# A change to a kernel

A Trainium2 kernel in raw Bass. Each change is traced through the code before it is run; then its result is given, and at the end why.

## The inputs

The reference program's inputs, by name, type and shape:

~~~text
x: float32 [8, 512, 512]
ctx_1024: float32 [8, 77, 512]
mask_Bx1xSxS2_ik1: int32 [8, 1, 512, 77]
L0_xattn_Wv: float32 [32, 32]
L0_xattn_Wk: float32 [32, 32]
L0_xattn_Wq: float32 [32, 32]
L0_xattn_Wo: float32 [512, 512]
L0_xattn_bo: float32 [512]
L0_ffn_w1: float32 [2048, 512]
L0_ffn_conv_w: float32 [2048, 1, 3]
L0_ffn_conv_b: float32 [2048]
L0_ffn_w2: float32 [512, 2048]
L1_xattn_Wq: float32 [1024, 512]
L1_xattn_bq: float32 [1024]
L1_xattn_Wk: float32 [1024, 512]
L1_xattn_bk: float32 [1024]
L1_xattn_Wv: float32 [1024, 512]
L1_xattn_bv: float32 [1024]
L1_xattn_Wo: float32 [512, 1024]
L1_ffn_moe_router: float32 [512, 8]
L1_ffn_moe_w13: float32 [8, 512, 2048]
L1_ffn_moe_w2: float32 [8, 1024, 512]
~~~

## The kernel

This version passes the check below. Parts that the changes do not touch are left out, as marked.

~~~python
from contextlib import ExitStack
import numpy as np
import concourse.bass as bass
from concourse import mybir
F32 = mybir.dt.float32
BF16 = mybir.dt.bfloat16
I32 = mybir.dt.int32
U32 = mybir.dt.uint32
ALU = mybir.AluOpType
ACT = mybir.ActivationFunctionType
AX = mybir.AxisListType
P = 128
B, S, D = 8, 512, 512
KEYS = 77
H = 16
TPS = S // P
NT = B * TPS
KD = D // P
BK = B * KEYS
# ... lines 20 to 23 left out
class Chain:
    def __init__(self, engine, sem, base=0):
        self.engine, self.sem, self.base, self.n = engine, sem, base, 0
    def __call__(self, instruction):
        self.n += 1
        instruction.then_inc(self.sem, 1)
        self.engine.wait_ge(self.sem, self.base + self.n)
def at_least(engine, sem, value):
    if not (isinstance(value, int) and value <= 0):
        engine.wait_ge(sem, value)
class Core:
    def __init__(self, nc, stack):
        sb = lambda name, shape, dt: stack.enter_context(nc.sbuf_tensor(name, shape, dt))
# ... lines 37 to 46 left out
def norm_on_dve(nc, dve, core, chain, variance_ready, root_ready):
# ... lines 48 to 52 left out
    nc.vector.tensor_scalar(mean, mean, -0.5, None, ALU.mult)
    nc.vector.tensor_scalar(var, var, 1.0 / D, EPS, ALU.mult, ALU.add)
    chain(nc.vector.tensor_tensor(gap, gap, gap, ALU.mult))
    nc.vector.scalar_tensor_tensor(var, gap, 0.25, var, ALU.mult, ALU.add).then_inc(variance_ready, 1)
    dve.wait_ge(root_ready, 1)
    chain(nc.vector.reciprocal(core.rstd[:, :], root))
    chain(nc.vector.tensor_tensor(work, core.rstd[:, :], core.rstd[:, :], ALU.mult))
    chain(nc.vector.tensor_tensor(work, work, var, ALU.mult))
    chain(nc.vector.tensor_scalar(work, work, -0.5, 1.5, ALU.mult, ALU.add))
    chain(nc.vector.tensor_tensor(core.rstd[:, :], core.rstd[:, :], work, ALU.mult))
    chain(nc.vector.tensor_tensor(core.shift[:, :], mean, core.rstd[:, :], ALU.mult))
# ... lines 64 to 66 left out
def context(nc, core, x_in, w, keys_out, values_out, sorted_x):
# ... lines 68 to 70 left out
    CH = {0: D // P, 1: 2 * D // P}
    BANKS = 8
    with ExitStack() as stack:
        sb = lambda name, shape, dt=F32: stack.enter_context(nc.sbuf_tensor("c_" + name, shape, dt))
        sem = lambda name: stack.enter_context(nc.semaphore("c_" + name))
# ... lines 76 to 85 left out
        bk = sb("bk", [P, CH[1]])
        keys = {n: sb(f"keys{n}", [P, CH[n], BK]) for n in CH}
        values = {n: sb(f"values{n}", [KEYS, B, CH[n] * P]) for n in CH}
# ... lines 89 to 96 left out
        for n in (0, 1):
            for c in range(CH[n]):
                products += [("keys", n, c, 0, 512), ("keys", n, c, 512, BK)]
            for b in range(B):
                for lo in range(0, CH[n] * P, 512):
                    products.append(("values", n, b, lo, lo + 512))
        @block.sync
        def _(sp):
# ... lines 105 to 116 left out
            for u, (kind, n, i, lo, hi) in enumerate(products):
                if kind == "keys" and hi == BK:
                    sp.wait_ge(product_copied, u + 1)
                    sp.dma_start(keys_out[n][:, i * P:(i + 1) * P, :].rearrange("b p k -> p b k"),
                                 keys[n][:, i, :].rearrange("p (b k) -> p b k", b=B)).then_inc(stored, 16)
                    made += 1
                elif kind == "values" and i == B - 1 and hi == CH[n] * P:
# ... lines 124 to 130 left out
        def _(pool):
# ... lines 132 to 142 left out
            pool.dma_start(sorted_x.rearrange("(s p) d -> p s d", p=P),
                           zero_row[:, :].unsqueeze(1).broadcast_to([P, SLOTS, D])).then_inc(cleared, 16)
# ... lines 145 to 188 left out
        def _(dve):
# ... lines 190 to 194 left out
            for q in range(QUARTERS):
                dve.wait_ge(x_in_sb[q], 16)
                with dve.Fori(0, per) as i:
                    t = i + q * per
                    row_stats(nc, core, stats, core.x[:, t, :], Chain(dve, steps, 2 * t), t)
def attention(nc, core, layer, w):
    L0 = layer == 0
    CH = 4 if L0 else 8
    HPC = H // CH
    DH = P // HPC
    SCALE = float(1.0 / np.sqrt(np.float32(D if L0 else DH)))
    NQ = 0 if L0 else CH
# ... lines 207 to 209 left out
    with ExitStack() as stack:
        sb = lambda name, shape, dt=F32: stack.enter_context(nc.sbuf_tensor(n + name, shape, dt))
        pb = lambda name, shape, dt=F32: stack.enter_context(nc.psum_tensor(n + name, shape, dt))
        sem = lambda name: stack.enter_context(nc.semaphore(n + name))
        keys_bd = sb("keys_bd", [P, CH, HPC * KEYS])
        xn = sb("xn", [P, TPS, D])
        xn_t = sb("xn_t", [P, KD, S])
        query = xn_t if L0 else sb("query", [P, CH, S])
# ... lines 218 to 223 left out
        mixed_t = sb("mixed_t", [P, CH, S])
        wo = sb("wo", [P, CH, D])
# ... lines 226 to 231 left out
        else:
            wq = sb("wq", [P, KD, CH * P])
            biases = sb("biases", [P, 2, CH])
# ... lines 235 to 242 left out
        bias_made = sem("bias_made"); xn_made = sem("xn_made"); bo_added = sem("bo_added")
        front_ready = sem("front_ready"); front_copied = sem("front_copied")
        scores_ready = sem("scores_ready"); scores_read = sem("scores_read"); shifted = sem("shifted")
        if not L0:
            scores_read = shifted
        exp_done = sem("exp_done"); probs_ready = sem("probs_ready")
        flip_ready = sem("flip_ready"); flip_copied = sem("flip_copied")
        mixed_ready = sem("mixed_ready"); mixed_copied = sem("mixed_copied")
        out_ready = sem("out_ready"); out_added = sem("out_added"); x_stored = sem("x_stored")
        steps = sem("steps"); soft_steps = sem("soft_steps"); back_steps = sem("back_steps")
# ... lines 253 to 259 stand in the diff
        def _(sp):
            sp.wait_ge(zeroed, 2)
            if L0:
                sp.dma_start(bo[:, :], w["bo"].partition_broadcast(P)).then_inc(small_in, 16)
            else:
                for i, name in enumerate(("bq", "bv")):
                    sp.dma_start(biases[:, i, :], w[name]).then_inc(small_in, 16)
                sp.dma_start(wq[:, :, :], w["wq_t"].rearrange("(k p) n -> p k n", p=P)).then_inc(weights_in, 16)
            sp.dma_start(wo[:, :, :], w["wo_t"].rearrange("(k p) n -> p k n", p=P)).then_inc(weights_in, 16)
            def fetch(b):
                if L0:
                    at_least(sp, bias_made, b)
                    sp.dma_start(mask[:, :, :], w["mask"][b].rearrange("(t p) n -> p t n", p=P)
                                 ).then_inc(mask_in, 16)
                at_least(sp, scores_ready, 2 * TPS * b)
# ... lines 275 to 278 left out
                at_least(sp, mixed_ready, CH * b)
# ... lines 280 to 285 left out
            with sp.Fori(1, B) as b:
                fetch(b)
        @block.gpsimd
        def _(pool):
            nc.gpsimd.memset(keys_bd[:, :, :], 0.0).then_inc(zeroed, 1)
            nc.gpsimd.memset(values[:, :, :], 0.0).then_inc(zeroed, 1)
            if L0:
                pool.wait_ge(small_in, 16)
                with pool.Fori(0, NT) as t:
# ... lines 295 to 298 left out
        def _(pe):
            pe.wait_ge(weights_in, 16 if L0 else 32)
            def flip_quarter(t, i, q):
                pe.wait_ge(probs_ready, 2 * t + q // 2 + 1)
                at_least(pe, flip_copied, QT * t + q - 1)
# ... lines 304 to 308 left out
            def iteration(b, has_front, has_back):
                seen = FR * b
                done = b - 1
                def norm_flip(i):
                    pe.wait_ge(xn_made, TPS * b + i + 1)
                    at_least(pe, front_copied, seen + i)
                    for k in range(KD):
                        last = nc.tensor.transpose(front[:, k * P:(k + 1) * P], xn[:, i, k * P:(k + 1) * P],
                                                   core.ident[:, :])
                    last.then_inc(front_ready, 1)
                def mix(c):
# ... lines 320 to 328 stand in the diff
                                                start=(j == 0), stop=(j == HPC - 1))
                    last.then_inc(mixed_ready, 1)
                for i in range(TPS):
                    if has_front:
                        norm_flip(i)
                    if has_back and i < 2:
                        flip_quarter(TPS * b - 1, TPS - 1, 2 * i)
                        flip_quarter(TPS * b - 1, TPS - 1, 2 * i + 1)
                for c in range(CH):
                    if has_front and not L0:
# ... lines 339 to 348 left out
                for i in range(TPS):
                    if has_front:
                        t = TPS * b + i
                        for half in range(2):
                            at_least(pe, scores_read, 2 * t + half - 1)
                            for c in range(CH // 2):
                                cc = half * CH // 2 + c
# ... lines 356 to 362 left out
                    if has_back:
                        pe.wait_ge(mixed_copied, CH * b)
                        pe.wait_ge(out_added, TPS * done + i)
                        for c in range(CH):
                            last = nc.tensor.matmul(back[:, :], mixed_t[:, c, i * P:(i + 1) * P], wo[:, c, :],
                                                    start=(c == 0), stop=(c == CH - 1))
                        last.then_inc(out_ready, 1)
# ... lines 370 to 372 left out
            iterations(pe, iteration)
        @block.scalar
        def _(act):
# ... lines 376 to 378 left out
            def flip_copy(b, i, q):
                act.wait_ge(flip_ready, QT * (TPS * b + i) + q + 1)
                if i == 0 and q == 0:
                    at_least(act, mixed_ready, CH * b)
# ... lines 383 to 385 left out
            def iteration(b, has_front, has_back):
                seen = FR * b
                done = b - 1
                if has_front:
                    at_least(act, scores_ready, 2 * TPS * b)
                    if not L0:
                        at_least(act, front_ready, seen)
                for i in range(TPS):
                    if has_front:
                        act.wait_ge(front_ready, seen + i + 1)
                        nc.scalar.activation(xn_t[:, :, i * P:(i + 1) * P],
                                             front[:, :].rearrange("p (k n) -> p k n", k=KD), ACT.Copy
                                             ).then_inc(front_copied, 1)
                    if has_back and i < 2:
                        flip_copy(b - 1, TPS - 1, 2 * i)
                        flip_copy(b - 1, TPS - 1, 2 * i + 1)
                for c in range(CH):
                    if has_front and not L0:
                        act.wait_ge(front_ready, seen + TPS + c + 1)
# ... lines 405 to 413 stand in the diff
                    if has_front:
                        for half in range(2):
                            act.wait_ge(shifted, 2 * (TPS * b + i) + half + 1)
                            nc.scalar.activation(e[:, i % 2, half, :], e[:, i % 2, half, :], ACT.Exp, scale=SCALE
                                                 ).then_inc(exp_done, 1)
                    if has_back:
                        t = TPS * done + i
                        act.wait_ge(out_added, t + 1)
                        nc.scalar.activation(core.x[:, t, :], fresh[:, i % 2, :], ACT.Copy).then_inc(x_stored, 1)
                    if has_front and i > 0:
                        for q in range(QT):
                            flip_copy(b, i - 1, q)
            iterations(act, iteration)
        @block.vector
        def _(dve):
# ... lines 429 to 431 left out
            def iteration(b, has_front, has_back):
                done = b - 1
                if has_front:
                    if L0:
                        dve.wait_ge(mask_in, 16 * (b + 1))
                        at_least(dve, scores_read, 2 * TPS * b)
                        nc.vector.tensor_scalar(bias[:, :, :], mask[:, :, :], 0, MASKED, ALU.is_equal, ALU.mult
                                                ).then_inc(bias_made, 1)
                    at_least(dve, front_ready, FR * b)
                    for i in range(TPS):
                        t = TPS * b + i
                        nc.vector.tensor_scalar(xn[:, i, :], core.x[:, t, :], column(core.rstd, t),
                                                column(core.shift, t), ALU.mult, ALU.add).then_inc(xn_made, 1)
                    if L0:
                        dve.wait_ge(bias_made, b + 1)
                for i in range(TPS):
                    if has_front:
# ... lines 449 to 478 left out
                        for half in range(2):
                            now = e[:, i % 2, half, :]
                            dve.wait_ge(exp_done, 2 * t + half + 1)
                            soft(nc.vector.tensor_reduce(total[:, half, :], heads(now), AX.X, ALU.add))
                            soft(nc.vector.reciprocal(inverse[:, half, :], total[:, half, :]))
                            nc.vector.tensor_tensor(heads(now), heads(now),
                                                    inverse[:, half, :].unsqueeze(2).broadcast_to(
                                                        [P, HALF, KEYS]), ALU.mult).then_inc(probs_ready, 1)
                    if has_back:
                        t = TPS * done + i
# ... lines 489 to 495 stand in the diff
                        row_stats(nc, core, stats, fresh[:, i % 2, :], Chain(dve, back_steps, 2 * t), t)
            iterations(dve, iteration)
def ffn(nc, core, w):
    HID = 4 * D
    HC = HID // P
    FULL = 127.0
    SMALLEST = 1e-5
    with ExitStack() as stack:
        sb = lambda name, shape, dt=F32: stack.enter_context(nc.sbuf_tensor("f_" + name, shape, dt))
        pb = lambda name, shape, dt=F32: stack.enter_context(nc.psum_tensor("f_" + name, shape, dt))
        sem = lambda name: stack.enter_context(nc.semaphore("f_" + name))
# ... lines 507 to 545 left out
        front_ready = sem("front_ready"); front_copied = sem("front_copied")
        row_ready = sem("row_ready"); row_copied = sem("row_copied")
        product_ready = sem("product_ready"); scaled_down = sem("scaled_down")
        centre_made = sem("centre_made"); conv_made = sem("conv_made"); hidden_made = sem("hidden_made")
        tops_made = sem("tops_made"); tops_flipped = sem("tops_flipped"); wide2_made = sem("wide2_made")
        row2_ready = sem("row2_ready"); row2_copied = sem("row2_copied")
        scaled_up = sem("scaled_up"); rounded = sem("rounded")
        out_ready = sem("out_ready"); out_added = sem("out_added"); x_stored = sem("x_stored")
        steps = sem("steps"); norm_steps = sem("norm_steps"); conv_steps = sem("conv_steps")
        top_steps = sem("top_steps"); back_steps = sem("back_steps")
# ... lines 556 to 562 stand in the diff
        def _(sp):
            sp.dma_start(raw.rearrange("p (k n) -> p k n", k=KD), w["w1_t"].rearrange("(k p) n -> p k n", p=P)
                         ).then_inc(w1_in, 16)
            sp.dma_start(conv_w[:, :, :], w["conv_w"]).then_inc(small_in, 16)
            sp.dma_start(conv_b[:, :], w["conv_b"]).then_inc(small_in, 16)
            sp.wait_ge(weights_made, 1)
            sp.dma_start(raw.rearrange("p (k n) -> p k n", k=HC), w["w2_t"].rearrange("(k p) n -> p k n", p=P)
                         ).then_inc(w2_in, 16)
        @block.gpsimd
        def _(pool):
# ... lines 573 to 575 left out
            def iteration(b, has_front, has_back):
                if has_back:
                    pool.wait_ge(row2_copied, b)
                    for j in range(HC):
                        nc.gpsimd.tensor_tensor(hidden[:, j, :], hidden[:, j, :], up2_row[:, :], ALU.mult
                                                ).then_inc(scaled_up, 1)
            iterations(pool, iteration)
        @block.tensor
        def _(pe):
# ... lines 585 to 590 left out
            def iteration(b, has_front, has_back):
                done = b - 1
                if has_front:
                    for i in range(TPS):
                        pe.wait_ge(xq_made, TPS * b + i + 1)
                        at_least(pe, front_copied, TPS * b + i)
                        for k in range(KD):
                            last = nc.tensor.transpose(front[:, k * P:(k + 1) * P], xq[:, i, k * P:(k + 1) * P],
                                                       core.ident_bf[:, :])
                        last.then_inc(front_ready, 1)
                    pe.wait_ge(wide_made, TPS * (b + 1))
                    at_least(pe, row_copied, b)
                    for i in range(TPS):
                        last = nc.tensor.matmul(row[:, i * P:(i + 1) * P], down_wide[:, i, :], core.ident[:, :],
                                                start=True, stop=True)
                    last.then_inc(row_ready, 1)
                    pe.wait_ge(front_copied, TPS * (b + 1))
                    for j in range(HC):
                        at_least(pe, scaled_down, HC * b + j - 1)
                        for k in range(KD):
                            last = nc.tensor.matmul(product[j % 2][:, :], w1[:, k, j * P:(j + 1) * P],
                                                    xq_t[:, k, :], start=(k == 0), stop=(k == KD - 1))
                        last.then_inc(product_ready, 1)
# ... lines 614 to 620 stand in the diff
                        last.then_inc(out_ready, 1)
                if has_front:
                    pe.wait_ge(tops_made, b + 1)
                    at_least(pe, wide2_made, b)
                    for i in range(TPS):
                        last = nc.tensor.transpose(tops_t[:, i * P:(i + 1) * P], tops[:, i * P:(i + 1) * P],
                                                   core.ident[:, :])
                    last.then_inc(tops_flipped, 1)
                    pe.wait_ge(wide2_made, b + 1)
                    at_least(pe, row2_copied, b)
                    for i in range(TPS):
                        last = nc.tensor.matmul(row2[:, i * P:(i + 1) * P], up2_wide[:, i, :], core.ident[:, :],
                                                start=True, stop=True)
                    last.then_inc(row2_ready, 1)
            iterations(pe, iteration)
        @block.scalar
        def _(act):
# ... lines 638 to 640 left out
            def iteration(b, has_front, has_back):
                done = b - 1
                if has_front:
                    at_least(act, product_ready, HC * b)
                    for i in range(TPS):
                        act.wait_ge(front_ready, TPS * b + i + 1)
                        nc.scalar.activation(xq_t[:, :, i * P:(i + 1) * P],
                                             front[:, :].rearrange("p (k n) -> p k n", k=KD), ACT.Copy
                                             ).then_inc(front_copied, 1)
                    act.wait_ge(row_ready, b + 1)
                    at_least(act, scaled_down, HC * b)
                    nc.scalar.activation(down_row[:, :], row[:, :], ACT.Copy, scale=mean[:, 0:1]
                                         ).then_inc(row_copied, 1)
                    def centre(j):
                        act.wait_ge(scaled_down, HC * b + j + 1)
                        at_least(act, hidden_made, HC * b + j - 1)
                        nc.scalar.activation(y[:, j % 2, :], padded[:, j % 2, 1:S + 1], ACT.Identity,
                                             bias=conv_b[:, j:j + 1], scale=conv_w[:, j, 1:2]
                                             ).then_inc(centre_made, 1)
                    centre(0)
                    for j in range(HC):
                        if j + 1 < HC:
                            centre(j + 1)
                        act.wait_ge(conv_made, HC * b + j + 1)
                        if has_back:
                            act.wait_ge(rounded, HC * done + j + 1)
                        nc.scalar.activation(hidden[:, j, :], y[:, j % 2, :], ACT.Silu).then_inc(hidden_made, 1)
                if has_back:
                    for i in range(TPS):
                        t = TPS * done + i
                        act.wait_ge(out_added, t + 1)
                        nc.scalar.activation(core.x[:, t, :], fresh[:, i % 2, :], ACT.Copy).then_inc(x_stored, 1)
                if has_front:
                    act.wait_ge(row2_ready, b + 1)
                    at_least(act, scaled_up, HC * b)
                    nc.scalar.activation(up2_row[:, :], row2[:, :], ACT.Copy).then_inc(row2_copied, 1)
            iterations(act, iteration)
        @block.vector
        def _(dve):
            chain = Chain(dve, steps)
            norm_on_dve(nc, dve, core, chain, variance_ready, root_ready)
            for i, (arrived, weights) in enumerate(((w1_in, w1), (w2_in, w2))):
# ... lines 683 to 687 left out
                chain(nc.vector.tensor_scalar(mean[:, i:i + 1], row[:, i:i + 1], 1.0 / (D * HID), SMALLEST,
                                              ALU.mult, ALU.max))
                chain(nc.vector.reciprocal(inv_mean[:, i:i + 1], mean[:, i:i + 1]))
                chain(nc.vector.tensor_scalar(raw, raw, inv_mean[:, i:i + 1], MAGIC, ALU.mult, ALU.add))
# ... lines 692 to 694 left out
            def iteration(b, has_front, has_back):
                done = b - 1
                if has_front:
                    norm = Chain(dve, norm_steps, 6 * TPS * b)
                    at_least(dve, front_ready, TPS * b)
                    at_least(dve, row_ready, b)
                    for i in range(TPS):
                        t = TPS * b + i
                        one = slice(i, i + 1)
                        norm(nc.vector.tensor_scalar(xn[:, :], core.x[:, t, :], column(core.rstd, t),
                                                     column(core.shift, t), ALU.mult, ALU.add))
# ... lines 706 to 709 left out
                        norm(nc.vector.tensor_scalar(up[:, one], up[:, one], FULL, None, ALU.mult))
                        nc.vector.tensor_scalar(down_wide[:, i, :], top[:, one].broadcast_to([P, P]), 1.0 / FULL,
                                                None, ALU.mult).then_inc(wide_made, 1)
                        norm(nc.vector.tensor_scalar(xn[:, :], xn[:, :], up[:, one], MAGIC, ALU.mult, ALU.add))
# ... lines 714 to 717 left out
                def scale_down(j):
                    dve.wait_ge(product_ready, HC * b + j + 1)
                    at_least(dve, centre_made, HC * b + j - 1)
                    at_least(dve, conv_made, HC * b + j - 1)
                    nc.vector.tensor_tensor(padded[:, j % 2, 1:S + 1], product[j % 2][:, :], down_row[:, :],
                                            ALU.mult).then_inc(scaled_down, 1)
                if has_front:
                    scale_down(0)
                for j in range(HC):
                    if has_front and j + 1 < HC:
                        scale_down(j + 1)
# ... lines 729 to 735 stand in the diff
                        dve.wait_ge(centre_made, HC * b + j + 1)
                        conv = Chain(dve, conv_steps, HC * b + j)
                        conv(nc.vector.scalar_tensor_tensor(y[:, j % 2, :], padded[:, j % 2, 0:S],
                                                            conv_w[:, j, 0:1], y[:, j % 2, :], ALU.mult, ALU.add))
                        nc.vector.scalar_tensor_tensor(y[:, j % 2, :], padded[:, j % 2, 2:S + 2],
                                                       conv_w[:, j, 2:3], y[:, j % 2, :], ALU.mult, ALU.add
                                                       ).then_inc(conv_made, 1)
                if has_front:
                    dve.wait_ge(hidden_made, HC * (b + 1))
                    nc.vector.tensor_reduce(tops[:, :], hidden[:, :, :].rearrange("p c n -> p n c"), AX.X, ALU.max,
                                            apply_absolute_value=True).then_inc(tops_made, 1)
                if has_back:
# ... lines 748 to 754 stand in the diff
                        row_stats(nc, core, stats, fresh[:, i % 2, :], Chain(dve, back_steps, 2 * t), t)
                if has_front:
                    small = Chain(dve, top_steps, 5 * b)
                    dve.wait_ge(tops_flipped, b + 1)
                    at_least(dve, row2_ready, b)
                    small(nc.vector.tensor_reduce(top2[:, :], tops_t[:, :].rearrange("p (i n) -> p i n", i=TPS),
                                                  AX.X, ALU.max))
                    small(nc.vector.tensor_scalar(top2[:, :], top2[:, :], SMALLEST, None, ALU.max))
                    small(nc.vector.reciprocal(up2[:, :], top2[:, :]))
                    small(nc.vector.tensor_scalar(up2[:, :], up2[:, :], FULL, None, ALU.mult))
                    small(nc.vector.tensor_scalar(down2[:, :], top2[:, :], mean[:, 1:2], 1.0 / FULL,
                                                  ALU.mult, ALU.mult))
                    nc.vector.tensor_copy(up2_wide[:, :, :], up2[:, :].unsqueeze(2).broadcast_to([P, TPS, P])
                                          ).then_inc(wide2_made, 1)
            iterations(dve, iteration)
EXPERTS = 8
MID = 1024
MC = MID // P
SLOTS = (2 * B * S) // P + EXPERTS
ROWS = SLOTS * P
def routing(nc, core, plan, w, sorted_x):
    E = EXPERTS
    with ExitStack() as stack:
        sb = lambda name, shape, dt=F32: stack.enter_context(nc.sbuf_tensor("r_" + name, shape, dt))
        pb = lambda name, shape, dt=F32: stack.enter_context(nc.psum_tensor("r_" + name, shape, dt))
        sem = lambda name: stack.enter_context(nc.semaphore("r_" + name))
# ... lines 781 to 783 left out
        before = sb("before", [P, P])
# ... lines 785 to 788 left out
        slot_i = sb("slot_i", [P, SLOTS], I32)
        slot_f = sb("slot_f", [P, SLOTS])
        slot_e = sb("slot_e", [P, SLOTS])
# ... lines 792 to 802 left out
        ends = sb("ends", [P, 2, E])
# ... lines 804 to 810 left out
        xn_made = sem("xn_made"); flipped = sem("flipped"); copied = sem("copied"); logits_ready = sem("logits_ready")
# ... lines 812 to 819 left out
        def _(pool):
            nc.gpsimd.memset(ones[:, :], 1.0).then_inc(made, 1)
            nc.gpsimd.iota(order_i[:, :], pattern=[[-1, E]], base=E, channel_multiplier=0).then_inc(constants, 1)
            nc.gpsimd.iota(slot_i[:, :], pattern=[[1, SLOTS]], base=0, channel_multiplier=0).then_inc(constants, 1)
# ... lines 824 to 827 left out
            for t in range(NT):
                for c in range(2):
                    pool.indirect_dma_start(
                        out=sorted_x, out_offset=bass.IndirectOffsetOnAxis(ap=plan.rows[:, c, t:t + 1], axis=0),
# ... lines 832 to 834 left out
        def _(pe):
# ... lines 836 to 842 left out
            for t in range(NT):
# ... lines 844 to 849 left out
                last.then_inc(flipped, 1)
# ... lines 851 to 860 left out
        def _(act):
            norm_on_act(nc, act, core, variance_ready, root_ready)
            for t in range(NT):
                act.wait_ge(flipped, t + 1)
# ... lines 865 to 869 left out
            nc.scalar.activation(plan.weights[:, 1, :], gap[:, :], ACT.Exp).then_inc(exp_made, 1)
        @block.vector
        def _(dve):
            chain = Chain(dve, steps)
            norm_on_dve(nc, dve, core, chain, variance_ready, root_ready)
            for t in range(NT):
                nc.vector.tensor_scalar(xn[:, t, :], core.x[:, t, :], column(core.rstd, t), column(core.shift, t),
                                        ALU.mult, ALU.add).then_inc(xn_made, 1)
# ... lines 878 to 884 left out
            for c in range(2):
                chain(nc.vector.tensor_reduce(best[:, c, :], logits[:, :, :], AX.X, ALU.max))
                chain(nc.vector.tensor_tensor(mark[:, :, :], logits[:, :, :], wide(best[:, c, :]), ALU.is_equal))
                chain(nc.vector.tensor_tensor(mark[:, :, :], mark[:, :, :], orders, ALU.mult))
                chain(nc.vector.tensor_reduce(rank[:, :], mark[:, :, :], AX.X, ALU.max))
                chain(nc.vector.tensor_tensor(chosen[:, c, :, :], orders, wide(rank[:, :]), ALU.is_equal))
                if c == 0:
                    chain(nc.vector.scalar_tensor_tensor(logits[:, :, :], chosen[:, c, :, :], -3e38,
                                                         logits[:, :, :], ALU.mult, ALU.add))
# ... lines 894 to 897 left out
            chain(nc.vector.tensor_scalar(denominator[:, :], plan.weights[:, 1, :], 1.0, None, ALU.add))
            chain(nc.vector.reciprocal(plan.weights[:, 0, :], denominator[:, :]))
            chain(nc.vector.tensor_tensor(plan.weights[:, 1, :], plan.weights[:, 1, :], plan.weights[:, 0, :],
                                          ALU.mult))
# ... lines 902 to 911 left out
            chain(nc.vector.tensor_scalar(slots_of[:, :], count, P - 1.0, 1.0 / P, ALU.add, ALU.mult))
# ... lines 913 to 915 left out
            chain(nc.vector.tensor_copy(ends[:, 0, :], slots_of[:, :]))
            at, far = 0, 1
            while far < E:
                new = 1 - at
                nc.vector.tensor_copy(ends[:, new, 0:far], ends[:, at, 0:far])
                chain(nc.vector.tensor_tensor(ends[:, new, far:E], ends[:, at, far:E], ends[:, at, 0:E - far],
                                              ALU.add))
                at, far = new, 2 * far
            end = ends[:, at, :]
            chain(nc.vector.tensor_copy(plan.ends[:, :], end))
            chain(nc.vector.tensor_scalar(slot_e[:, :], slot_f[:, :], ends[:, at, 0:1], None, ALU.is_ge))
            for x in range(1, E - 1):
                chain(nc.vector.scalar_tensor_tensor(slot_e[:, :], slot_f[:, :], ends[:, at, x:x + 1],
                                                     slot_e[:, :], ALU.is_ge, ALU.add))
            chain(nc.vector.tensor_copy(plan.expert[:, :], slot_e[:, :]))
            chain(nc.vector.tensor_tensor(starts[:, :], end, slots_of[:, :], ALU.subtract))
            chain(nc.vector.tensor_tensor(place[:, :, :], prefix[:, now, :, :], tile_p[:, :, :], ALU.subtract))
            chain(nc.vector.tensor_tensor(place[:, :, :], place[:, :, :], above_p[:, :, :], ALU.add))
            chain(nc.vector.scalar_tensor_tensor(place[:, :, :], starts[:, :].unsqueeze(1).broadcast_to([P, NT, E]),
                                                 float(P), place[:, :, :], ALU.mult, ALU.add))
            for c in range(2):
                chain(nc.vector.tensor_tensor(mark[:, :, :], chosen[:, c, :, :], place[:, :, :], ALU.mult))
                chain(nc.vector.tensor_reduce(rows[:, c, :], mark[:, :, :], AX.X, ALU.add))
            nc.vector.tensor_copy(plan.rows[:, :, :], rows[:, :, :]).then_inc(rows_made, 1)
class Plan:
    def __init__(self, nc, stack):
        sb = lambda name, shape, dt: stack.enter_context(nc.sbuf_tensor(name, shape, dt))
        self.rows = sb("plan_rows", [P, 2, NT], U32)
        self.weights = sb("plan_weights", [P, 2, NT], F32)
        self.ends = sb("plan_ends", [P, EXPERTS], I32)
        self.expert = sb("plan_expert", [P, SLOTS], I32)
def experts(nc, core, plan, w, sorted_x, sorted_y):
    with ExitStack() as stack:
        sb = lambda name, shape, dt=F32: stack.enter_context(nc.sbuf_tensor("e_" + name, shape, dt))
        pb = lambda name, shape, dt=F32: stack.enter_context(nc.psum_tensor("e_" + name, shape, dt))
        sem = lambda name: stack.enter_context(nc.semaphore("e_" + name))
        w13 = sb("w13", [P, 2, KD, 2 * MID])
        w2 = sb("w2", [P, 2, MC, D])
        x_rows = sb("x_rows", [P, 2, D])
        x_t = sb("x_t", [P, 2, KD, P])
        gate = sb("gate", [P, 2, 512])
        mid = sb("mid", [P, 2, 512])
        mid_t = sb("mid_t", [P, MC, P])
        y_rows = sb("y_rows", [P, 2, D])
        token = sb("token", [1, 1])
        gate_up = [pb(f"gate_up{h}", [P, 2, 512]) for h in range(2)]
        flip = pb("flip", [P, 512])
        mid_flip = [pb(f"mid_flip{h}", [P, 512]) for h in range(2)]
        out = pb("out", [P, 512])
# ... lines 965 to 971 stand in the diff
        block = stack.enter_context(nc.Block("experts"))
        PAIRS = SLOTS // 2
        def slots(engine, slot):
            slot(0, 0, True, False)
            slot(1, 1, False, False)
            with engine.Fori(1, PAIRS - 1) as pair:
                slot(2 * pair, 0, False, False)
                slot(2 * pair + 1, 1, False, False)
            slot(SLOTS - 2, 0, False, False)
            slot(SLOTS - 1, 1, False, True)
# ... lines 982 to 998 stand in the diff
                return a[bass.ds(s * P, P), :] if not isinstance(s, int) else a[s * P:(s + 1) * P, :]
            for s in range(2):
                sp.dma_start(x_rows[:, s, :], slot_rows(sorted_x, s)).then_inc(x_in[s], 16)
            def slot(s, u, first, last):
                if not isinstance(s, int) or s + 2 < SLOTS:
                    sp.wait_ge(flipped, s + 1)
                    sp.dma_start(x_rows[:, u, :], slot_rows(sorted_x, s + 2)).then_inc(x_in[u], 16)
                sp.wait_ge(out_copied, s + 1)
                sp.dma_start(slot_rows(sorted_y, s), y_rows[:, u, :]).then_inc(y_out[u], 16)
            slots(sp, slot)
# ... lines 1009 to 1011 left out
        def _(pe):
            def flip_x(s, u):
                pe.wait_ge(x_in[u], 16 * (s // 2 + 1))
                at_least(pe, x_copied, s)
# ... lines 1016 to 1018 left out
                last.then_inc(flipped, 1)
            def half_products(s, u, half, expert):
                at_least(pe, mid_made, 2 * s + half - 1)
                for part in range(2):
                    for k in range(KD):
                        col = part * MID + half * 512
                        last = nc.tensor.matmul(gate_up[half][:, part, :], x_t[:, u, k, :],
                                                w13[:, bass.ds(expert % 2, 1), k, col:col + 512],
                                                start=(k == 0), stop=(k == KD - 1))
                last.then_inc(halves_ready, 1)
            def flip_mid(s, half):
                pe.wait_ge(mid_made, 2 * s + half + 1)
                at_least(pe, mid_copied, 2 * s + half - 1)
                for j in range(MC // 2):
                    last = nc.tensor.transpose(mid_flip[half][:, j * P:(j + 1) * P],
                                               mid[:, half, j * P:(j + 1) * P], core.ident[:, :])
                last.then_inc(mid_flipped, 1)
            def output(s, expert):
                pe.wait_ge(mid_copied, 2 * s + 2)
                at_least(pe, out_copied, s)
                for j in range(MC):
                    last = nc.tensor.matmul(out[:, :], mid_t[:, j, :], w2[:, bass.ds(expert % 2, 1), j, :],
                                            start=(j == 0), stop=(j == MC - 1))
                last.then_inc(out_ready, 1)
            def expert_of(s):
                return pe.value_load(plan.expert[0:1, bass.ds(s, 1)], min_val=0, max_val=EXPERTS - 1)
# ... lines 1045 to 1052 stand in the diff
                    flip_x(s + 1, 1 - u)
                if not first:
                    flip_mid(s - 1, 1)
                half_products(s, u, 1, expert)
                if not first:
                    output(s - 1, expert_of(s - 1))
                flip_mid(s, 0)
            slots(pe, slot)
            flip_mid(SLOTS - 1, 1)
            output(SLOTS - 1, expert_of(SLOTS - 1))
        @block.scalar
        def _(act):
            def x_copy(s, u):
                act.wait_ge(flipped, s + 1)
                at_least(act, halves_ready, 2 * s - 2)
                nc.scalar.activation(x_t[:, u, :, :], flip[:, :].rearrange("p (k n) -> p k n", k=KD), ACT.Copy
                                     ).then_inc(x_copied, 1)
            def gates(s, half):
                act.wait_ge(halves_ready, 2 * s + half + 1)
                at_least(act, mid_made, 2 * s + half - 1)
                nc.scalar.activation(gate[:, half, :], gate_up[half][:, 0, :], ACT.Silu).then_inc(gate_made, 1)
            def out_copy(s, u):
                act.wait_ge(out_ready, s + 1)
# ... lines 1076 to 1087 left out
            out_copy(SLOTS - 1, 1)
        @block.vector
        def _(dve):
            def multiply(s, half):
                dve.wait_ge(gate_made, 2 * s + half + 1)
                at_least(dve, mid_flipped, 2 * s + half - 1)
                nc.vector.tensor_tensor(mid[:, half, :], gate[:, half, :], gate_up[half][:, 1, :], ALU.mult
                                        ).then_inc(mid_made, 1)
            def mid_copy(s, half):
                dve.wait_ge(mid_flipped, 2 * s + half + 1)
                if half == 0:
                    at_least(dve, out_ready, s)
# ... lines 1100 to 1109 left out
            mid_copy(SLOTS - 1, 1)
def combine(nc, core, plan, sorted_y, out):
    BUFFERS = 4
    with ExitStack() as stack:
        sb = lambda name, shape, dt=F32: stack.enter_context(nc.sbuf_tensor("o_" + name, shape, dt))
        sem = lambda name: stack.enter_context(nc.semaphore("o_" + name))
# ... lines 1116 to 1120 left out
        def _(pool):
            for t in range(NT):
                if t >= BUFFERS:
                    pool.wait_ge(added, t - BUFFERS + 1)
                for c in range(2):
                    pool.indirect_dma_start(
                        out=y[:, t % BUFFERS, c, :], out_offset=None, in_=sorted_y,
                        in_offset=bass.IndirectOffsetOnAxis(ap=plan.rows[:, c, t:t + 1], axis=0)
                    ).then_inc(gathered[t % BUFFERS], 16)
        @block.vector
        def _(dve):
            for t in range(NT):
                dve.wait_ge(gathered[t % BUFFERS], 32 * (t // BUFFERS + 1))
                nc.vector.scalar_tensor_tensor(core.x[:, t, :], y[:, t % BUFFERS, 0, :], plan.weights[:, 0, t:t + 1],
                                               core.x[:, t, :], ALU.mult, ALU.add).then_inc(first_added, 1)
                dve.wait_ge(first_added, t + 1)
                nc.vector.scalar_tensor_tensor(core.x[:, t, :], y[:, t % BUFFERS, 1, :], plan.weights[:, 1, t:t + 1],
                                               core.x[:, t, :], ALU.mult, ALU.add).then_inc(added, 1)
# ... lines 1139 to 1148 left out
def program(nc, t):
    with ExitStack() as stack:
        core = Core(nc, stack)
        scratch = lambda name, shape, dt=F32: nc.dram_tensor(name, shape, dt).ap()
        keys = {n: scratch(f"keys{n}", [B, (1 + n) * D, KEYS]) for n in (0, 1)}
        values = {n: scratch(f"values{n}", [B, KEYS, (1 + n) * D]) for n in (0, 1)}
# ... lines 1155 to 1157 left out
        attention(nc, core, 0, dict(keys=keys[0], values=values[0], mask=t["mask"], wo_t=t["wo0_t"], bo=t["bo0"]))
        ffn(nc, core, t)
        attention(nc, core, 1, dict(keys=keys[1], values=values[1], wq_t=t["wq1_t"], wo_t=t["wo1_t"],
                                    bq=t["bq1"], bv=t["bv1"]))
        plan = Plan(nc, stack)
        routing(nc, core, plan, t, sorted_x)
        experts(nc, core, plan, t, sorted_x, sorted_y)
        combine(nc, core, plan, sorted_y, t["out"])
def layouts(i):
# ... lines 1167 to 1170 left out
    return {
        "x": c(a["x"].reshape(B * S, D)),
        "ctx_t": c(ctx.reshape(BK, D).T),
        "mask": c(a["mask_Bx1xSxS2_ik1"].reshape(B, S, KEYS)),
# ... lines 1175 to 1184 left out
def kernel(**inputs):
# ... lines 1186 to 1191 left out
    tensors["out"] = nc.dram_tensor("out", [B * S, D], F32, kind="ExternalOutput").ap()
    program(nc, tensors)
    done = run_bass_kernel_spmd(nc, [{"in_" + name: a for name, a in arrays.items()}], core_ids=[0])
    return np.asarray(done.results[0]["out"]).reshape(B, S, D)
~~~

## The check

Each version is built for the chip and then run in the instruction-level simulator with its race detector on. The run must end, and the outputs must be finite and agree with the reference within bounds. A version can fail by a data race, a semaphore race, a deadlock, NaN or inf, wrong values, a read of memory that it has not written, or a refusal by the build. The simulator fills memory that was never written with NaN and refuses most reads of bytes that still belong to an earlier tile. The race detector takes semaphore waits and drains, with what follows from them, as order. Queue order serves between TensorE's matmuls and transposes, except in the row-tile case below; on another engine it does not order a compute instruction's write after an earlier compute instruction's read, whatever the distance. It also counts as data races, when nothing orders them, two engines on one PSUM bank and 32-partition quadrant, reads included; two matmuls from different row tiles of one tiling mode into one bank and quadrant; and two Pool instructions in which different Q7 cores both read or both write the same 16 partitions, the cores being counted from each operand's start partition. A wait on an engine's compute instruction covers its earlier compute instructions. Most reads of SBUF or PSUM bytes last written under another tensor's name are refused, padding included.

## Change 1, to the kernel above

~~~diff
--- before.py
+++ after.py
@@ -253,7 +253,8 @@
         block = stack.enter_context(nc.Block(f"attention{layer}"))
         def iterations(engine, iteration):
             iteration(0, True, False)
-            with engine.Fori(1, B) as b:
+            iteration(1, True, True)
+            with engine.Fori(2, B) as b:
                 iteration(b, True, True)
             iteration(B, False, True)
         @block.sync
@@ -320,9 +321,9 @@
                     if c == 0:
                         pe.wait_ge(flip_copied, QT * TPS * b)
                         pe.wait_ge(values_in, 16 * HPC * b)
-                        pe.wait_ge(out_added, TPS * done)
+                        at_least(pe, out_added, TPS * done)
                     else:
-                        pe.wait_ge(mixed_copied, CH * done + c)
+                        at_least(pe, mixed_copied, CH * done + c)
                     for j in range(HPC):
                         last = nc.tensor.matmul(back[:, :], values[:, c * HPC + j, :],
                                                 probs_t[:, c * HPC + j, :],
@@ -405,9 +406,9 @@
                         nc.scalar.activation(query[:, c, :], front[:, :], ACT.Identity, bias=biases[:, 0, c:c + 1]
                                              ).then_inc(front_copied, 1)
                     if has_back:
-                        act.wait_ge(mixed_ready, CH * done + c + 1)
+                        at_least(act, mixed_ready, CH * done + c + 1)
                         if c == 0:
-                            act.wait_ge(out_ready, TPS * done)
+                            at_least(act, out_ready, TPS * done)
                         nc.scalar.activation(mixed_t[:, c, :], back[:, :], ACT.Identity,
                                              bias=0.0 if L0 else biases[:, 1, c:c + 1]).then_inc(mixed_copied, 1)
                 for i in range(TPS):
@@ -489,7 +490,7 @@
                         if L0:
                             dve.wait_ge(bo_added, t + 1)
                         dve.wait_ge(out_ready, t + 1)
-                        dve.wait_ge(x_stored, TPS * done if i < 2 else t - 1)
+                        at_least(dve, x_stored, TPS * done if i < 2 else t - 1)
                         nc.vector.tensor_tensor(fresh[:, i % 2, :], core.x[:, t, :], back[:, :], ALU.add
                                                 ).then_inc(out_added, 1)
                         dve.wait_ge(out_added, t + 1)
@@ -556,7 +557,8 @@
         block = stack.enter_context(nc.Block("ffn"))
         def iterations(engine, iteration):
             iteration(0, True, False)
-            with engine.Fori(1, B) as b:
+            iteration(1, True, True)
+            with engine.Fori(2, B) as b:
                 iteration(b, True, True)
             iteration(B, False, True)
         @block.sync
@@ -614,7 +616,7 @@
                 if has_back:
                     pe.wait_ge(rounded, HC * b)
                     for i in range(TPS):
-                        pe.wait_ge(out_added, TPS * done if i < 2 else TPS * done + i - 1)
+                        at_least(pe, out_added, TPS * done if i < 2 else TPS * done + i - 1)
                         for j in range(HC):
                             last = nc.tensor.matmul(out[i % 2][:, :], hq[:, j, i * P:(i + 1) * P], w2[:, j, :],
                                                     start=(j == 0), stop=(j == HC - 1))
@@ -729,7 +731,7 @@
                     if has_back:
                         dve.wait_ge(scaled_up, HC * done + j + 1)
                         if j == 0:
-                            dve.wait_ge(out_ready, TPS * done)
+                            at_least(dve, out_ready, TPS * done)
                         nc.vector.tensor_scalar(hq[:, j, :], hidden[:, j, :], MAGIC, MAGIC, ALU.add, ALU.subtract
                                                 ).then_inc(rounded, 1)
                     if has_front:
@@ -748,7 +750,7 @@
                     for i in range(TPS):
                         t = TPS * done + i
                         dve.wait_ge(out_ready, t + 1)
-                        dve.wait_ge(x_stored, TPS * done if i < 2 else t - 1)
+                        at_least(dve, x_stored, TPS * done if i < 2 else t - 1)
                         nc.vector.scalar_tensor_tensor(fresh[:, i % 2, :], out[i % 2][:, :], down2[:, i:i + 1],
                                                        core.x[:, t, :], ALU.mult, ALU.add).then_inc(out_added, 1)
                         dve.wait_ge(out_added, t + 1)
@@ -965,7 +967,7 @@
         w_in = [sem(f"w_in{i}") for i in range(2)]
         x_in = [sem(f"x_in{i}") for i in range(2)]
         y_out = [sem(f"y_out{i}") for i in range(2)]
-        place_free = sem("place_free"); flipped = sem("flipped"); x_copied = sem("x_copied")
+        place_free = sem("place_free"); experts_in = sem("experts_in"); flipped = sem("flipped"); x_copied = sem("x_copied")
         halves_ready = sem("halves_ready"); gate_made = sem("gate_made"); mid_made = sem("mid_made")
         mid_flipped = sem("mid_flipped"); mid_copied = sem("mid_copied")
         out_ready = sem("out_ready"); out_copied = sem("out_copied")
@@ -982,17 +984,27 @@
         @block.gpsimd
         def _(pool):
             nc.gpsimd.memset(token[:, :], 0.0).then_inc(place_free, 1)
-            pool.wait_ge(place_free, 1)
-            for x in range(EXPERTS):
-                if x >= 2:
-                    end = pool.value_load(plan.ends[0:1, x - 2:x - 1], min_val=0, max_val=SLOTS)
-                    pool.wait_ge(out_ready, end)
-                    nc.gpsimd.tensor_tensor(token[:, :], token[:, :], token[:, :], ALU.mult).then_inc(place_free, 1)
-                    pool.wait_ge(place_free, x)
+            def load(x):
                 pool.dma_start(w13[:, x % 2, :, :], w["w13"][x].rearrange("(k p) n -> p k n", p=P)
                                ).then_inc(w_in[x % 2], 16)
                 pool.dma_start(w2[:, x % 2, :, :], w["w2"][x].rearrange("(k p) n -> p k n", p=P)
                                ).then_inc(w_in[x % 2], 16)
+            def announce(x):
+                pool.wait_ge(w_in[x % 2], 32 * (x // 2 + 1))
+                pool.wait_ge(place_free, max(1, x - 1))
+                nc.gpsimd.tensor_tensor(token[:, :], token[:, :], token[:, :], ALU.mult).then_inc(experts_in, 1)
+            load(0)
+            load(1)
+            announce(0)
+            for x in range(2, EXPERTS):
+                announce(x - 1)
+                end = pool.value_load(plan.ends[0:1, x - 2:x - 1], min_val=1, max_val=SLOTS)
+                pool.wait_ge(experts_in, x)
+                pool.wait_ge(out_ready, end)
+                nc.gpsimd.tensor_tensor(token[:, :], token[:, :], token[:, :], ALU.mult).then_inc(place_free, 1)
+                pool.wait_ge(place_free, x)
+                load(x)
+            announce(EXPERTS - 1)
         @block.sync
         def _(sp):
             def slot_rows(a, s):
@@ -1045,8 +1057,7 @@
             flip_x(0, 0)
             def slot(s, u, first, last):
                 expert = expert_of(s)
-                pe.wait_ge(w_in[0], 32 * ((expert + 2) // 2))
-                pe.wait_ge(w_in[1], 32 * ((expert + 1) // 2))
+                pe.wait_ge(experts_in, expert + 1)
                 pe.wait_ge(x_copied, s + 1)
                 half_products(s, u, 0, expert)
                 if not last:
~~~

### Trace

1. Hunks in order.
   - Attention `iterations`: trip 1 unrolled with integer b=1, `Fori(2, B)` after it.
   - Attention PE `mix`: waits on `out_added` and `mixed_copied` go through `at_least`.
   - Attention ScalarE: `mixed_ready` and `out_ready` waits, same wrapper.
   - Attention VectorE: `x_stored` wait, same wrapper.
   - ffn `iterations`: same unrolling. ffn PE `out_added`, VectorE `out_ready` and `x_stored`: same wrapper.
   - experts: new semaphore `experts_in`.
   - experts Pool: `load`, `announce`, a new order of work, extra in-place `tensor_tensor` on `token`, `min_val=1` on the end load.
   - experts PE `slot`: two `w_in` waits become `pe.wait_ge(experts_in, expert + 1)`.

2. Attention unrolling. The engines now run trips 0, 1, 2..7, 8, the same sequence as 0, 1..7, 8. `sp` keeps its own `sp.Fori(1, B)` with `fetch(b)`, so it still fetches for 1..7. Formulas such as `FR * b` and `TPS * b` give the same values at b=1 as the register form did.

3. Which waits vanish at b=1? `at_least` drops only integers not above 0. With `done = 0`: `TPS * done` is 0 (dropped, trivially true); `CH * done + c` for c=1 is 1 (kept); `CH * done + c + 1` is at least 1 (kept); `TPS * done if i < 2 else t - 1` gives 0, 0, 1, 2, so i=2 and 3 keep their waits. Only waits that any value meets are lost.

4. Is a plain wait at zero left? `pe.wait_ge(out_added, TPS * done + i)` at b=1, i=0 waits for 0. A counter at 0 satisfies that at once, as it did when the register held 0 in the loop. An integer threshold of 0 is an ordinary wait form, so no refusal is visible here.

5. ffn at b=1: `out_added` thresholds for i=0..3 are 0, 0, 1, 2; `out_ready` at j=0 is 0; `x_stored` gives 0, 0, 1, 2. `rounded` on ScalarE is `HC * done + j + 1`, positive and untouched. Same order as before.

6. experts, PE against Pool. Can PE start on weights not landed? `announce(x)` first executes `pool.wait_ge(w_in[x % 2], 32 * (x // 2 + 1))`: x=0 waits 32 on `w_in[0]`, x=1 waits 32 on `w_in[1]`, x=2 waits 64 on `w_in[0]`, x=7 waits 128 on `w_in[1]`. Each load adds 2 × 16. Two DMAs share one semaphore, but the threshold is their full sum and the next load on that semaphore comes only after it was met. The Trainium skill's "DMA: Bandwidth & Descriptors" says only the full increment shows landed data, and the full one is awaited. PE then waits `expert + 1`, which means announces 0..expert all finished. That closes.

7. Overwrite of a weight half. `load(2)` follows `pool.wait_ge(out_ready, end)` with end = ends[0]; `output` for the last slot of expert 0 is later on PE than its `half_products`, so both uses of half 0 are over. For x=7 the end is ends[5], same argument for half 1.

8. Deadlock? First slot of expert 2 is s=ends[1]; PE waits `experts_in` 3, that is announce(2), the first thing in trip x=3. It needs load(2), which needs `out_ready` ≥ ends[0]. On reaching slot s, PE has issued outputs through s-2, a count of ends[1]-1, at least ends[0] when expert 1 owns a slot. The wait on ends[1] comes after announce(2), so it blocks nothing needed. Last: expert 7 needs announce(7) after load(7) after ends[5]; the same count holds. `min_val=1` needs expert 0 to own a slot, which 8192 assignments over 8 experts make very likely; the data are not printed.

9. `token` accesses on Pool, in order. Memset gives `place_free` 1. announce(0): waits `w_in[0]` 32, waits `place_free` max(1, -1) = 1, then `tensor_tensor(token, token, token)`, increment `experts_in` to 1. The memset is therefore ordered before it.

10. Next is trip x=2, whose first line is `announce(x - 1)` = announce(1): waits `w_in[1]` 32, waits `place_free` max(1, 0) = 1, then a second `tensor_tensor` reading and writing `token`. Does any wait between the two see the first one's completion? The first increments only `experts_in`; no `experts_in` wait stands before the second. `w_in[1]` is raised by DMAs issued before announce(0), and `place_free` 1 comes from the memset. Nothing orders the pair.

11. Could Pool's queue order serve? All of [1,1] lies on partition 0, one Q7 core, so two cores are not involved. Yet the check accepts semaphore waits and drains, and says queue order outside TensorE does not put a write after an earlier read. The first op reads `token`, the second writes those 4 bytes; there is a write and a re-read of the same bytes as well. The Trainium skill's "GPSIMD Engine Reference" states that completion gates those that wait on the semaphore and does not hold back the next Pool instruction. The suspicion stands: it happens on every schedule, since both announces always run.

12. Later trips. x=2 continues `pool.wait_ge(experts_in, 2)`, which orders the pair for the `place_free` op; then `place_free` reaches 2 and is waited for. announce(2) in trip 3 starts after `place_free` 2 was waited for. Trip 7 ends with `place_free` 7 waited for, before announce(7). Only the 0→1 pair is open.

13. Weighing: the unrollings preserve order, the weight handoff holds, and no cycle appears. One pair of unordered accesses to `token` is certain. Its value is 0 × 0, so numbers would not reveal it; the race detector should report a data race on Pool in experts.

Verdict before the run: it fails with a data race (chance of passing: 6 in 100).

### Result

The version failed with a data race.

~~~text
RaceCondition: Single-core race (core 0)
READ(e_token) without proper synchronization with prior op WRITE(e_token) which is Pool instruction #290, but this READ is only synchronized with Pool instructions through #285.
Prior Instruction I-7772 :  PL TensorTensor wait:S[e_place_free]>=1 out=[dt.float32@e_token_set:[[1, 1], [1, 1]]] in=[dt.float32@e_token_set:[[1, 1], [1, 1]], dt.float32@e_token_set:[[1, 1], [1, 1]]] op=AluOpType.mult  update:S[e_experts_in]++1
Current Instruction I-7775 :  PL TensorTensor wait:S[e_place_free]>=1 out=[dt.float32@e_token_set:[[1, 1], [1, 1]]] in=[dt.float32@e_token_set:[[1, 1], [1, 1]], dt.float32@e_token_set:[[1, 1], [1, 1]]] op=AluOpType.mult  update:S[e_experts_in]++1
~~~

## Trying a fix

Step 10 found it: I-7772, Pool instruction #290, is announce(0), and I-7775 is announce(1), synchronized only through #285. Both wait for `e_place_free` 1; nothing waits for the first's `e_experts_in`. `announce(x)` must wait for x such increments, in its one shared body.

~~~diff
--- before.py
+++ after.py
@@ -993,4 +993,5 @@
                 pool.wait_ge(w_in[x % 2], 32 * (x // 2 + 1))
                 pool.wait_ge(place_free, max(1, x - 1))
+                at_least(pool, experts_in, x)
                 nc.gpsimd.tensor_tensor(token[:, :], token[:, :], token[:, :], ALU.mult).then_inc(experts_in, 1)
             load(0)
~~~

Before announce(x), exactly x announces have been issued, so the wait can be met and orders both `token` and the `experts_in` increments that PE counts. x = 0 adds no wait. No memory or semaphore is added. The remaining risk is a fault that the race stopped the run from reaching: `min_val=1`, or a deadlock if expert 1 owns no slot. Both look unlikely with 8192 assignments. Chance of passing: 92 in 100.

The patched version passed the check.

The pass confirms that the wait closes the pair and that `min_val=1` and the handoff hold for this input; the patched version was not run on a chip. The patch cures the fault and keeps the change whole; from x = 2 on the wait repeats an order already there. The try's "nothing waits for the first's `e_experts_in`" is true only of Pool's queue up to `announce(1)`: Pool's `pool.wait_ge(experts_in, x)` waits for it later, and PE's `pe.wait_ge(experts_in, expert + 1)` waits for it too.

## Why change 1 failed

The deciding rule comes from the check: outside TensorE, a dependent access needs a wait or a drain. In the original kernel the memset was followed by `pool.wait_ge(place_free, 1)`, and every `token` multiply by `pool.wait_ge(place_free, x)`.

A chip would likely be unharmed (not run): by the Trainium skill's GPSIMD page a core finishes its share of one instruction before starting the next, and both multiplies use partition 0, hence one core.

The trace in hindsight. Step 10 decided it and holds. Step 12's recount holds too: the trips for x = 2 to 7 each wait for `experts_in` at x before the second multiply and for `place_free` at x after it, so only the 0 to 1 pair is open. The patched version keeps the unrolled iterations and `min_val=1`, and it passed, which settles the doubts of steps 4 and 8 for the simulator and this input. Step 8 rested on a guess about the data, which are not printed, and it named too few experts: `min_val=1` needs a slot for expert 0, and the count before `load(x)` needs a slot for expert x - 1, so for x = 2 to 7 it needs one for each of experts 1 to 6.

To carry over. When a dummy Pool instruction on a shared scratch tile is added to raise a new semaphore, check each consecutive pair, the first two above all, for a wait or a drain that implies the earlier one has completed.
